# A change to a kernel

A Trainium2 kernel in Tile for eight cores. Each change is traced through the code before it is run; then its result is given, and at the end why.

## The reference

~~~python
import numpy as np
import jax
import jax.numpy as jnp
def _softmax(x, axis=-1):
    return jax.nn.softmax(x, axis=axis)
def _gelu(x):
    return jax.nn.gelu(x, approximate=True)
def _silu(x):
    return jax.nn.silu(x)
def _sigmoid(x):
    return jax.nn.sigmoid(x)
def _layernorm(x, axis=-1, eps=1e-05):
    m = jnp.mean(x, axis=axis, keepdims=True)
    v = jnp.var(x, axis=axis, keepdims=True)
    return (x - m) / jnp.sqrt(v + eps)
def _scatter_add(tgt, idx, src, axis=0):
    return tgt.at[idx].add(src)
def _segment_sum(src, seg, n):
    return jax.ops.segment_sum(src, seg, n)
kernel_name = 'mk_macaron_d1_jaxref_r4_87b581'
def setup_float32(seed: int=0):
    np.random.seed(seed)
    _w = jnp.asarray
    def _L0_attn_setup():
        import jax, jax.numpy as jnp
        import numpy as np
        EPS = 1e-15
        HEAD_DIM = 32
        PAD_VAL = 1.0
        key = jax.random.key(0)
        k1, k2, k3, k4 = jax.random.split(key, 4)
        B, N, C = (2, 1024, 512)
        s = 1.0 / np.sqrt(C).astype(np.float32)
        x = jax.random.normal(k1, (B, N, C), jnp.float32)
        w_qkv = jax.random.normal(k2, (3 * C, C), jnp.float32) * s
        w_proj = jax.random.normal(k3, (C, C), jnp.float32) * s
        b_proj = jax.random.normal(k4, (C,), jnp.float32) * 0.01
        return {'x': x, 'w_qkv': w_qkv, 'w_proj': w_proj, 'b_proj': b_proj}
    _L0_attn_in = _L0_attn_setup()
    def _L0_ffn_setup():
        import jax, jax.numpy as jnp
        import numpy as np
        GROUP_SIZE = 64
        def ternary_quant(w_fp32, g=GROUP_SIZE):
            w = w_fp32.astype(jnp.bfloat16)
            w_g = w.reshape(-1, g)
            scale = jnp.clip(jnp.mean(jnp.abs(w_g), axis=-1, keepdims=True), 1e-08, None)
            q = jnp.clip(jnp.round(w_g / scale), -1, 1)
            w_hat = (q * scale).reshape(w.shape)
            return w + jax.lax.stop_gradient(w_hat - w)
        def rms_norm(x):
            eps = jnp.finfo(x.dtype).eps.astype(jnp.float32)
            xf = x.astype(jnp.float32)
            inv = jax.lax.rsqrt(jnp.mean(xf * xf, axis=-1, keepdims=True) + eps)
            return (xf * inv).astype(x.dtype)
        key = jax.random.key(0)
        k1, k2, k3 = jax.random.split(key, 3)
        B, S, D = (2, 512, 512)
        H = 4 * D
        x = jax.random.normal(k1, (B, S, D), dtype=jnp.float32).astype(jnp.bfloat16)
        w_gate_up = jax.random.normal(k2, (2 * H, D), dtype=jnp.float32) * 0.02
        w_proj = jax.random.normal(k3, (D, H), dtype=jnp.float32) * 0.02
        return {'x': x, 'w_gate_up': w_gate_up, 'w_proj': w_proj}
    _L0_ffn_in = _L0_ffn_setup()
    _d = {'L0_attn_x': _L0_attn_in['x'], 'L0_attn_w_qkv': _L0_attn_in['w_qkv'], 'L0_attn_w_proj': _L0_attn_in['w_proj'], 'L0_attn_b_proj': _L0_attn_in['b_proj'], 'L0_ffn_w_gate_up': _L0_ffn_in['w_gate_up'], 'L0_ffn_w_proj': _L0_ffn_in['w_proj']}
    _x0 = _d['L0_attn_x']
    _d['L0_attn_x'] = jax.random.normal(jax.random.fold_in(jax.random.key(0), 1), (4, 512, 512), dtype=_x0.dtype)
    del _x0
    return _d
def reference_float32(L0_attn_x, L0_attn_w_qkv, L0_attn_w_proj, L0_attn_b_proj, L0_ffn_w_gate_up, L0_ffn_w_proj):
    def _L0_attn_ref(x, w_qkv, w_proj, b_proj):
        import jax, jax.numpy as jnp
        import numpy as np
        EPS = 1e-15
        HEAD_DIM = 32
        PAD_VAL = 1.0
        B, N, C = x.shape
        d = HEAD_DIM
        h = C // d
        qkv = (x @ w_qkv.T).reshape(B, N, 3, C)
        q, k, v = (qkv[:, :, 0], qkv[:, :, 1], qkv[:, :, 2])
        def to_heads(t):
            return t.reshape(B, N, h, d).transpose(0, 2, 3, 1)
        q = jax.nn.relu(to_heads(q))
        k = jax.nn.relu(to_heads(k))
        v = to_heads(v)
        v_pad = jnp.pad(v, ((0, 0), (0, 0), (0, 1), (0, 0)), constant_values=PAD_VAL)
        vk = jnp.einsum('bhen,bhdn->bhed', v_pad, k)
        out = jnp.einsum('bhed,bhdn->bhen', vk, q)
        out = out[:, :, :-1] / (out[:, :, -1:] + EPS)
        out = out.reshape(B, C, N).transpose(0, 2, 1)
        return out @ w_proj.T + b_proj
    def _L0_ffn_ref(x, w_gate_up, w_proj):
        import jax, jax.numpy as jnp
        import numpy as np
        GROUP_SIZE = 64
        def ternary_quant(w_fp32, g=GROUP_SIZE):
            w = w_fp32.astype(jnp.bfloat16)
            w_g = w.reshape(-1, g)
            scale = jnp.clip(jnp.mean(jnp.abs(w_g), axis=-1, keepdims=True), 1e-08, None)
            q = jnp.clip(jnp.round(w_g / scale), -1, 1)
            w_hat = (q * scale).reshape(w.shape)
            return w + jax.lax.stop_gradient(w_hat - w)
        def rms_norm(x):
            eps = jnp.finfo(x.dtype).eps.astype(jnp.float32)
            xf = x.astype(jnp.float32)
            inv = jax.lax.rsqrt(jnp.mean(xf * xf, axis=-1, keepdims=True) + eps)
            return (xf * inv).astype(x.dtype)
        wq_gu = ternary_quant(w_gate_up)
        gu = jnp.einsum('bsd,hd->bsh', x, wq_gu)
        gate, up = jnp.split(gu, 2, axis=-1)
        h = jax.nn.silu(gate) * up
        hn = rms_norm(h)
        wq_p = ternary_quant(w_proj)
        return jnp.einsum('bsh,dh->bsd', hn, wq_p)
    x = L0_attn_x
    x = x + 0.5 * _L0_ffn_ref(_layernorm(x, axis=-1), L0_ffn_w_gate_up, L0_ffn_w_proj)
    x = x + _L0_attn_ref(_layernorm(x, axis=-1), L0_attn_w_qkv, L0_attn_w_proj, L0_attn_b_proj)
    x = x + 0.5 * _L0_ffn_ref(_layernorm(x, axis=-1), L0_ffn_w_gate_up, L0_ffn_w_proj)
    return x
_drawn_inputs = setup_float32
def setup_float32(seed=0):
    import zlib
    import numpy as np
    out = dict(_drawn_inputs(seed))
    spreads = {}
    factors = {'L0_attn_b_proj': 6.522}
    for name, (base, spread) in spreads.items():
        noise = np.random.default_rng([zlib.crc32(name.encode()), seed]).standard_normal(out[name].shape)
        drawn = base * np.exp(spread * noise) if base else spread * noise
        out[name] = jnp.asarray(drawn.astype(out[name].dtype))
    for name, factor in factors.items():
        out[name] = (out[name] * factor).astype(out[name].dtype)
    return out
def setup_inputs():
    return {k: jnp.asarray(v).astype(jnp.bfloat16) for k, v in setup_float32(0).items()}
def reference(**inputs):
    out = reference_float32(**{k: v.astype(jnp.float32) for k, v in inputs.items()})
    return jax.tree.map(lambda v: v.astype(jnp.bfloat16), out)
~~~

## The kernel

This version passes the check below. Lines that stand in the diff are not repeated here, as marked.

~~~python
import numpy as np
import ml_dtypes
from concourse import bass, mybir
from concourse.libnrt import (
    PhysicalAddress,
    get_dma_mask_from_physical,
    logical_to_physical_core_id,
)
BF = mybir.dt.bfloat16
F32 = mybir.dt.float32
# ... lines 11 to 20 stand in the diff
        "L0_ffn_w_gate_up": (("core_a", "core_b", "hbm"), None),
        "L0_ffn_w_proj": (None, ("core_a", "core_b", "hbm")),
        "L0_attn_w_proj": (("core_a", "core_b", "hbm"), None),
    }
def _consts():
# ... lines 26 to 41 stand in the diff
    wpa = ins["L0_attn_w_proj"]
# ... lines 43 to 279 stand in the diff
~~~

## The check

Each version is built for the chip and then run in the instruction-level simulator with its race detector on. The run must end, and the outputs must be finite and agree with the reference within bounds. A version can fail by a data race, a semaphore race, a deadlock, NaN or inf, wrong values, a read of memory that it has not written, or a refusal by the build. The simulator fills memory that was never written with NaN and refuses most reads of bytes that still belong to an earlier tile. Tile gives a tile its slot at its first write; tiles of one tag take their slots in the order in which the code first writes them, while other ready work may be reordered; a deadlock over slots is found when the kernel is built.

## Change 1, to the kernel above

~~~diff
--- before.py
+++ after.py
@@ -11,10 +11,9 @@
 ACT = mybir.ActivationFunctionType
 ALU = mybir.AluOpType
 ENG = mybir.EngineType
-NTOK = 256
-D = 512
 LN_EPS = 1e-5
 RMS_EPS = 1.1920928955078125e-07
+DEN_EPS = 1e-15
 def input_shard_spec():
     return {
         "L0_attn_x": (("core_a", "core_b"), "hbm", None),
@@ -26,16 +25,15 @@
     p = np.arange(128)
     ident = np.eye(128, dtype=np.float32)
     blk64 = (p[:, None] // 64 == p[None, :] // 64) / 128.0
-    mask = np.zeros((128, 132), np.float32)
-    mask[:, :128] = p[:, None] // 32 == p[None, :] // 32
-    mask[:, 128:] = p[:, None] // 32 == np.arange(4)[None, :]
-    return np.concatenate([ident, blk64, mask], axis=1).astype(ml_dtypes.bfloat16)
+    maskh = (p[:, None] // 32 == p[None, :] // 32) * 1.0
+    mask4 = (p[:, None] // 32 == np.arange(4)[None, :]) * 1.0
+    return np.concatenate([ident, blk64, maskh, mask4], axis=1).astype(ml_dtypes.bfloat16)
 def _node_core(arm, rank):
     lg = arm.logical - arm.logical % 8 + rank
     return logical_to_physical_core_id(lg, arm.node_id_4, trn_type="TRN2")
 def kernel(tc, ins, outs):
     nc = tc.nc
-    x = ins["L0_attn_x"].flatten_outer_dims() if hasattr(ins["L0_attn_x"], "flatten_outer_dims") else ins["L0_attn_x"][:, :, :].flatten_outer_dims()
+    x = ins["L0_attn_x"][:, :, :].flatten_outer_dims()
     wgu = ins["L0_ffn_w_gate_up"]
     wpf = ins["L0_ffn_w_proj"]
     wqkv = ins["L0_attn_w_qkv"]
@@ -43,237 +41,425 @@
     bpa = ins["L0_attn_b_proj"]
     out = outs[0][:, :, :].flatten_outer_dims()
     consts_d = nc.inline_tensor(_consts(), name="consts_tab")
+    PE, VE, SE, PO, SP = nc.tensor, nc.vector, nc.scalar, nc.gpsimd, nc.sync
     sb = tc.tile_pool(name="sb", bufs=1)
     wk = tc.tile_pool(name="wk", bufs=2)
     ps = tc.psum_pool(name="ps", bufs=1)
-    with sb as sb, wk as wk, ps as ps:
-        wraw = []
-        for i in range(4):
-            t = sb.tile([128, 512], BF, name=f"wraw{i}")
-            nc.sync.dma_start(out=t[:], in_=wgu[128 * i : 128 * (i + 1), :])
-            wraw.append(t)
+    with sb as sb, wk as wk, ps as ps, tc.manual_schedule():
+        wraw = [sb.tile([128, 512], BF, name=f"wraw{i}") for i in range(4)]
         consts = sb.tile([128, 388], BF, name="consts")
-        nc.scalar.dma_start(out=consts[:], in_=consts_d[:, :])
+        x0 = [sb.tile([128, 512], BF, name=f"x0_{t}") for t in range(2)]
+        wpraw = sb.tile([128, 4, 256], BF, name="wpraw")
+        awraw = [sb.tile([128, 512], BF, name=f"awraw{j}") for j in range(2)]
+        bias_b = sb.tile([128, 512], BF, name="bias_b")
+        SP.dma_start(out=wraw[0][:], in_=wgu[0:128, :])
+        SE.dma_start(out=consts[:], in_=consts_d[:, :])
+        SP.dma_start(out=x0[0][:], in_=x[0:128, :])
+        SE.dma_start(out=x0[1][:], in_=x[128:256, :])
+        for i in range(1, 4):
+            SP.dma_start(out=wraw[i][:], in_=wgu[128 * i : 128 * (i + 1), :])
+        SP.dma_start(out=wpraw[:], in_=wpf.rearrange("(t p) h -> p t h", p=128))
+        pid = SP.partition_id()
+        SP.dma_start(out=awraw[0][:], in_=wqkv[bass.ds(pid * 128, 128), :])
+        SP.dma_start(out=awraw[1][0:64, :], in_=wqkv[bass.ds(pid * 64 + 1024, 64), :])
+        SP.dma_start(out=awraw[1][64:128, :], in_=wpa[:, :])
+        SP.dma_start(out=bias_b[:], in_=bpa[:].unsqueeze(0).to_broadcast([128, 512]))
         ident = consts[:, 0:128]
         blk64 = consts[:, 128:256]
-        mask = consts[:, 256:388]
-        x0 = sb.tile([128, 2, 512], BF, name="x0")
-        nc.scalar.dma_start(out=x0[:], in_=x.rearrange("(t p) f -> p t f", p=128))
-        bias_b = sb.tile([128, 512], BF, name="bias_b")
-        pid = nc.sync.partition_id()
-        wpraw = sb.tile([128, 4, 256], BF, name="wpraw")
-        nc.sync.dma_start(out=wpraw[:], in_=wpf.rearrange("(t p) h -> p t h", p=128))
-        awraw = sb.tile([128, 2, 512], BF, name="awraw")
-        nc.sync.dma_start(out=awraw[:, 0, :], in_=wqkv[bass.ds(pid * 128, 128), :])
-        nc.sync.dma_start(out=awraw[0:64, 1, :], in_=wqkv[bass.ds(pid * 64 + 1024, 64), :])
-        nc.sync.dma_start(out=awraw[64:128, 1, :], in_=wpa[:, :])
-        nc.sync.dma_start(out=bias_b[:], in_=bpa[:].unsqueeze(0).to_broadcast([128, 512]) if hasattr(bpa[:], "to_broadcast") else bpa[:].partition_broadcast(128))
-        ones1 = sb.tile([128, 1], BF, name="ones1")
-        nc.vector.memset(ones1[:], 1.0)
-        mhalf = sb.tile([128, 2], F32, name="mhalf")
-        nc.vector.memset(mhalf[:], -0.5)
-        vaug = sb.tile([128, 2, 4, 132], BF, name="vaug")
-        nc.gpsimd.memset(vaug[:, :, :, 128:132], 1.0)
-        gu_g = [sb.tile([128, 8, 4, 128], BF, name=f"gug{c}") for c in range(4)]
-        gu_m = [sb.tile([128, 4, 128], BF, name=f"gum{c}") for c in range(4)]
+        maskh = consts[:, 256:384]
+        mask4 = consts[:, 384:388]
+        gu_g = [sb.tile([128, 8, 4, 128], BF, name=f"gug{c}") for c in range(1, 4)]
+        gu_m = [sb.tile([128, 4, 128], BF, name=f"gum{c}") for c in range(1, 4)]
+        g0_g = [sb.tile([128, 8, 2, 128], BF, name=f"g0g{h}") for h in range(2)]
+        g0_m = [sb.tile([128, 2, 128], BF, name=f"g0m{h}") for h in range(2)]
         wp_g = [sb.tile([128, 8, 512], BF, name=f"wpg{u}") for u in range(2)]
         wp_m = [sb.tile([128, 512], BF, name=f"wpm{u}") for u in range(2)]
         aw_g = sb.tile([128, 8, 2, 4, 128], BF, name="awg")
         aw_m = sb.tile([128, 2, 4, 128], BF, name="awm")
-        kv_m = sb.tile([128, 4, 132], BF, name="kvm")
-        kv_p = sb.tile([128, 4, 132], BF, name="kvp")
-        o_m = [sb.tile([128, 512], BF, name=f"om{t}") for t in range(2)]
-        o_g = [sb.tile([128, 8, 512], BF, name=f"og{t}") for t in range(2)]
-        nc.gpsimd.memset(kv_p[:], 0.0)
-        for t in range(2):
-            nc.gpsimd.memset(o_g[t][:], 0.0)
-        shared = [t[:] for t in gu_g + wp_g + [aw_g, kv_p] + o_g]
-        PE, VE, SE, PO = nc.tensor, nc.vector, nc.scalar, nc.gpsimd
-        with tc.collective(replica_groups=[list(range(8))], shared_outs=shared, sems=10) as cc:
+        kv_m = sb.tile([128, 4, 33], BF, name="kvm")
+        kv_p = sb.tile([128, 4, 33], BF, name="kvp")
+        o_m = [sb.tile([128, 512], BF, name="om0")] + [sb.tile([128, 256], BF, name=f"om1{h}") for h in range(2)]
+        o_g = [sb.tile([128, 8, 512], BF, name="og0")] + [sb.tile([128, 8, 256], BF, name=f"og1{h}") for h in range(2)]
+        warm = sb.tile([128, 512], BF, name="warm")
+        ones1 = sb.tile([128, 1], BF, name="ones1")
+        mhalf = sb.tile([128, 2], F32, name="mhalf")
+        dum = sb.tile([128, 1], F32, name="dum")
+        vaug = sb.tile([128, 2, 16, 33], BF, name="vaug")
+        PO.memset(warm[:], 0.0)
+        VE.memset(ones1[:], 1.0)
+        VE.memset(mhalf[:], -0.5)
+        VE.memset(dum[:], 0.0)
+        for t in range(3):
+            VE.memset(o_g[t][:], 0.0)
+        PO.memset(vaug[:, :, :, 32:33], 1.0)
+        SE.activation(dum[:], dum[:], ACT.Silu)
+        def mm_bank():
+            return ps.tile([128, 512], F32, name="mm", tag="mm", bufs=4)
+        def tp_bank():
+            return ps.tile([128, 4, 128], BF, name="tp", tag="tp", bufs=2)
+        def warm_up(n):
+            wb = ps.tile([128, 512], F32, name="big", tag="big", bufs=1)
+            for _ in range(n):
+                PE.matmul(wb[:], lhsT=warm[:, 0:128], rhs=warm[:], start=True, stop=True)
+        shared = [t[:] for t in gu_g + g0_g + wp_g + [aw_g, kv_p] + o_g]
+        with tc.collective(replica_groups=[list(range(8))], shared_outs=shared, sems=12) as cc:
             sems = list(cc.sems)
             def gather(dst, src, k):
-                inc = cc.remote_dma_broadcast_einops(
-                    dst, src, remote_sem=sems[k], repeat="R p f -> S p R f"
-                )
+                inc = cc.remote_dma_broadcast_einops(dst, src, remote_sem=sems[k], repeat="R p f -> S p R f")
                 cc.wait_inc(sems[k], inc, acquire=[dst])
-            def quant(dst, wT, n, S, tag):
-                ab = wk.tile([128, 512], BF, name="q_ab")
-                sg = wk.tile([128, 512], BF, name="q_sg")
-                SE.activation(ab[:, :n], wT, ACT.Abs, scale=2.0)
-                SE.activation(sg[:, :n], wT, ACT.Sign)
-                return ab, sg
-            def quant_fin(dst, ab, sg, Sp, n):
-                sc = wk.tile([128, 512], BF, name="q_sc")
-                m = wk.tile([128, 512], BF, name="q_m")
-                tt = wk.tile([128, 512], BF, name="q_t")
-                VE.tensor_scalar(sc[:, :n], Sp, 1e-8, None, ALU.max)
-                PO.tensor_tensor(tt[:, :n], sg[:, :n], sc[:, :n], ALU.mult)
-                VE.tensor_tensor(m[:, :n], ab[:, :n], sc[:, :n], ALU.is_gt)
-                VE.tensor_tensor(dst, m[:, :n], tt[:, :n], ALU.mult)
-            def gu_chunk(c):
-                n, p0, src = 128, 0, wraw[c]
-                wT = ps.tile([128, 4, 128], BF, name="tp", tag="tp", bufs=2)
+            def q_abs(tp, n):
+                ab = wk.tile([128, 512], BF, name="q_ab", tag="q_ab", bufs=4)
+                SE.activation(ab[:, :n], tp, ACT.Abs, scale=2.0)
+                return ab
+            def q_sgn(tp, n):
+                sg = wk.tile([128, 512], BF, name="q_sg", tag="q_sg", bufs=4)
+                SE.activation(sg[:, :n], tp, ACT.Sign)
+                return sg
+            def q_mean(ab, n):
+                S = ps.tile([128, 512], F32, name="big", tag="big", bufs=1)
+                PE.matmul(S[:, :n], lhsT=blk64, rhs=ab[:, :n], start=True, stop=True)
+                return S
+            def q_fin(dst, S, ab, sg, n):
+                sc = wk.tile([128, 512], BF, name="q_sc", tag="q_sc", bufs=2)
+                u = wk.tile([128, 512], BF, name="q_u", tag="q_u", bufs=2)
+                v = wk.tile([128, 512], BF, name="q_v", tag="q_v", bufs=2)
+                VE.tensor_scalar(sc[:, :n], S[:, :n], 1e-8, None, ALU.max)
+                VE.tensor_tensor(v[:, :n], sg[:, :n], sc[:, :n], ALU.mult)
+                VE.tensor_tensor(u[:, :n], ab[:, :n], sc[:, :n], ALU.is_gt)
+                VE.tensor_tensor(dst, u[:, :n], v[:, :n], ALU.mult)
+            def flat(ap):
+                return ap.rearrange("p k n -> p (k n)")
+            def gu_T(c):
+                tp = tp_bank()
                 for k in range(4):
-                    PE.transpose(wT[:, k], src[p0 : p0 + n, 128 * k : 128 * (k + 1)], ident[p0 : p0 + n, p0 : p0 + n])
-                ab, sg = quant(None, wT[:].rearrange("p k n -> p (k n)"), 4 * n, None, c)
-                Sp = ps.tile([128, 512], F32, name="mm", tag="mm", bufs=3)
-                PE.matmul(Sp[:, : 4 * n], lhsT=blk64, rhs=ab[:, : 4 * n], start=True, stop=True)
-                quant_fin(gu_m[c][:].rearrange("p k n -> p (k n)"), ab, sg, Sp[:, : 4 * n], 4 * n)
-                gather(gu_g[c][:].rearrange("p R k n -> p R (k n)"), gu_m[c][:].rearrange("p k n -> p (k n)"), c)
-            def layernorm_T(src, xnT, t):
-                st = wk.tile([128, 6], F32, name="ln_st")
-                mv = wk.tile([128, 2], F32, name="ln_mv")
-                rs = wk.tile([128, 2], F32, name="ln_rs")
-                xn = wk.tile([128, 512], BF, name="ln_xn")
-                VE.bn_stats(st[:], src)
-                VE.bn_aggr(mv[:], st[:])
-                VE.tensor_scalar(rs[:, 0:1], mv[:, 1:2], LN_EPS, None, ALU.add)
-                PO.tensor_tensor(rs[:, 1:2], rs[:, 0:1], mhalf[:, 0:1], ALU.pow)
-                VE.tensor_scalar(xn[:], src, mv[:, 0:1], rs[:, 1:2], ALU.subtract, ALU.mult)
-                return xn
-            def ln_transpose(xn, xnT, t, eng):
-                tp = ps.tile([128, 4, 128], BF, name="tp", tag="tp", bufs=2)
+                    PE.transpose(tp[:, k], wraw[c][:, 128 * k : 128 * (k + 1)], ident)
+                return flat(tp[:])
+            def wp_T(u):
+                tp = tp_bank()
+                for t in range(4):
+                    PE.transpose(tp[:, t], wpraw[:, t, 128 * u : 128 * (u + 1)], ident)
+                return flat(tp[:])
+            def ln_stats(srcs):
+                st = wk.tile([128, 2, 6], F32, name="ln_st", tag="ln_st", bufs=4)
+                for i, s in enumerate(srcs):
+                    VE.bn_stats(st[:, i, :], s)
+                return st
+            def ln_aggr(st, n):
+                mv = wk.tile([128, 2], F32, name="ln_mv", tag="ln_mv", bufs=4)
+                VE.bn_aggr(mv[:], st[:, 0:n, :])
+                return mv
+            def ln_rstd(mv):
+                rs = wk.tile([128, 1], F32, name="ln_rs", tag="ln_rs", bufs=4)
+                ve = wk.tile([128, 1], F32, name="ln_ve", tag="ln_ve", bufs=4)
+                VE.tensor_scalar(ve[:], mv[:, 1:2], LN_EPS, None, ALU.add)
+                PO.tensor_tensor(rs[:], ve[:], mhalf[:, 0:1], ALU.pow)
+                return rs, ve
+            def transpose4(src):
+                tp = tp_bank()
                 for k in range(4):
-                    PE.transpose(tp[:, k], xn[:, 128 * k : 128 * (k + 1)], ident)
-                if eng == "act":
-                    SE.activation(xnT[:, :, 128 * t : 128 * (t + 1)], tp[:], ACT.Copy)
-                else:
-                    VE.tensor_copy(xnT[:, :, 128 * t : 128 * (t + 1)], tp[:])
-            def gu_weights(i, k):
+                    PE.transpose(tp[:, k], src[:, 128 * k : 128 * (k + 1)], ident)
+                return tp
+            def gu_w(j, R, k):
+                if j == 0:
+                    g = g0_g[k // 2]
+                    return g[:, R, k % 2, :], g[:, R + 4, k % 2, :]
+                return gu_g[j - 1][:, R, k, :], gu_g[j - 1][:, R + 4, k, :]
+            def wp_w(i):
                 j, R = i // 4, i % 4
-                return gu_g[j][:, R, k, :], gu_g[j][:, R + 4, k, :]
-            def ffn_unit(i, xnT, hT, ssp):
-                gp = ps.tile([128, 512], F32, name="mm", tag="mm", bufs=3)
-                for half in range(2):
-                    for k in range(4):
+                return wp_g[j % 2][:, 2 * R + j // 2, :]
+            def unit_mm(bank, i, xnT, ks, tok=slice(0, 256), half_w=256, off=0):
+                for h in range(2):
+                    for k in ks:
                         PE.matmul(
-                            gp[:, 256 * half : 256 * (half + 1)],
-                            lhsT=gu_weights(i, k)[half],
-                            rhs=xnT[:, k, :],
+                            bank[:, 256 * h + off : 256 * h + off + half_w],
+                            lhsT=gu_w(i // 4, i % 4, k)[h],
+                            rhs=xnT[:, k, tok],
                             start=(k == 0),
                             stop=(k == 3),
+                            skip_group_check=True,
                         )
-                sl = wk.tile([128, 256], BF, name="f_sl")
-                SE.activation(sl[:], gp[:, 0:256], ACT.Silu)
-                VE.tensor_tensor(hT[:, i, :], gp[:, 256:512], sl[:], ALU.mult)
-                sq = wk.tile([128, 256], BF, name="f_sq")
-                PO.tensor_tensor(sq[:], hT[:, i, :], hT[:, i, :], ALU.mult)
+            def unit_post(bank, hT_dst):
+                sl = wk.tile([128, 256], BF, name="f_sl", tag="f_sl", bufs=3)
+                SE.activation(sl[:], bank[:, 0:256], ACT.Silu)
+                VE.tensor_tensor(hT_dst, bank[:, 256:512], sl[:], ALU.mult)
+                sq = wk.tile([128, 256], BF, name="f_sq", tag="f_sq", bufs=4)
+                PO.tensor_tensor(sq[:], hT_dst, hT_dst, ALU.mult)
                 return sq
-            def ffn_ss(i, sq, ssp):
+            def rms_inv(ssp, n):
+                iv = wk.tile([128, 2], F32, name="f_iv", tag="f_iv", bufs=4)
+                inv = wk.tile([128, 2], F32, name="f_inv", tag="f_inv", bufs=4)
+                VE.tensor_scalar(iv[:, :n], ssp, 4.0 / 2048.0, 4.0 * RMS_EPS, ALU.mult, ALU.add)
+                PO.tensor_tensor(inv[:, :n], iv[:, :n], mhalf[:, :n], ALU.pow)
+                return inv
+            warm_up(6)
+            tps = []
+            for h in range(2):
+                tp = tp_bank()
+                for k in range(2):
+                    PE.transpose(tp[:, k], wraw[0][:, 128 * (2 * h + k) : 128 * (2 * h + k + 1)], ident)
+                tps.append(flat(tp[:, 0:2, :]))
+            abs0 = [q_abs(tps[h], 256) for h in range(2)]
+            S0 = ps.tile([128, 512], F32, name="big", tag="big", bufs=1)
+            sg0 = [q_sgn(tps[h], 256) for h in range(2)]
+            Sm = [None, None]
+            for h in range(2):
+                Sm[h] = mm_bank()
+                PE.matmul(Sm[h][:, 0:256], lhsT=blk64, rhs=abs0[h][:, 0:256], start=True, stop=True)
+            st = [ln_stats([x0[t][:]]) for t in range(2)]
+            mv = [ln_aggr(st[t], 1) for t in range(2)]
+            rs = [ln_rstd(mv[t])[0] for t in range(2)]
+            xn = [wk.tile([128, 512], BF, name="ln_xn", tag="ln_xn", bufs=2) for t in range(2)]
+            q_fin(flat(g0_m[0][:]), Sm[0], abs0[0], sg0[0], 256)
+            gather(g0_g[0][:].rearrange("p R k n -> p R (k n)"), flat(g0_m[0][:]), 0)
+            for t in range(2):
+                VE.tensor_scalar(xn[t][:], x0[t][:], mv[t][:, 0:1], rs[t][:], ALU.subtract, ALU.mult)
+            q_fin(flat(g0_m[1][:]), Sm[1], abs0[1], sg0[1], 256)
+            gather(g0_g[1][:].rearrange("p R k n -> p R (k n)"), flat(g0_m[1][:]), 1)
+            tp = gu_T(1)
+            ab, sg = q_abs(tp, 512), q_sgn(tp, 512)
+            S1 = q_mean(ab, 512)
+            xnT1 = sb.tile([128, 4, 256], BF, name="xnT1")
+            for t in range(2):
+                tpx = transpose4(xn[t])
+                SE.activation(xnT1[:, :, 128 * t : 128 * (t + 1)], tpx[:], ACT.Copy)
+            q_fin(flat(gu_m[0][:]), S1, ab, sg, 512)
+            gather(gu_g[0][:].rearrange("p R k n -> p R (k n)"), flat(gu_m[0][:]), 2)
+            def prep_gu(c):
+                tp = gu_T(c)
+                return q_abs(tp, 512), q_sgn(tp, 512)
+            def fin_gu(c, ab, sg):
+                S = q_mean(ab, 512)
+                q_fin(flat(gu_m[c - 1][:]), S, ab, sg, 512)
+                gather(gu_g[c - 1][:].rearrange("p R k n -> p R (k n)"), flat(gu_m[c - 1][:]), c + 1)
+            def prep_wp(u):
+                tp = wp_T(u)
+                return q_abs(tp, 512), q_sgn(tp, 512)
+            def fin_wp(u, ab, sg):
+                S = q_mean(ab, 512)
+                q_fin(wp_m[u][:], S, ab, sg, 512)
+                gather(wp_g[u][:], wp_m[u][:], 5 + u)
+            def prep_aw():
+                for j in range(2):
+                    tp = tp_bank()
+                    for k in range(4):
+                        PE.transpose(tp[:, k], awraw[j][:, 128 * k : 128 * (k + 1)], ident)
+                    SE.activation(aw_m[:, j], tp[:], ACT.Copy)
+                gather(aw_g[:].rearrange("p R j k n -> p R (j k n)"), aw_m[:].rearrange("p j k n -> p (j k n)"), 7)
+            hT1 = sb.tile([128, 16, 256], BF, name="hT1")
+            ssp = ps.tile([128, 2], F32, name="ss", tag="ss", bufs=1)
+            pend = []
+            def ss1(i, sq):
                 for t in range(2):
                     PE.matmul(ssp[:, t : t + 1], lhsT=sq[:, 128 * t : 128 * (t + 1)], rhs=ones1[:], start=(i == 0 and t == 0), stop=(i == 15), skip_group_check=True)
-            def ffn(xnT, resid, dst, name):
-                hT = sb.tile([128, 16, 256], BF, name="hT_" + name)
-                ssp = ps.tile([128, 2], F32, name="ss", tag="ss", bufs=1)
-                prev = None
-                for i in range(16):
-                    sq = ffn_unit(i, xnT, hT, ssp)
-                    if prev is not None:
-                        ffn_ss(i - 1, prev, ssp)
-                    prev = sq
-                inv = wk.tile([128, 2, 2], F32, name="f_inv")
-                for t in range(2):
-                    op = ps.tile([128, 512], F32, name="mm", tag="mm", bufs=3)
-                    for i in range(16):
-                        PE.matmul(op[:], lhsT=hT[:, i, 128 * t : 128 * (t + 1)], rhs=wp_g[(i // 4) % 2][:, 2 * (i % 4) + i // 8, :], start=(i == 0), stop=(i == 15))
-                        if t == 0 and i == 3:
-                            ffn_ss(15, prev, ssp)
-                            VE.tensor_scalar(inv[:, 0, :], ssp[:], 4.0 / 2048.0, 4.0 * RMS_EPS, ALU.mult, ALU.add)
-                            PO.tensor_tensor(inv[:, 1, :], inv[:, 0, :], mhalf[:], ALU.pow)
-                    VE.scalar_tensor_tensor(dst(t), op[:], inv[:, 1, t : t + 1], resid(t), ALU.mult, ALU.add)
-                    yield t
-            gu_chunk(0)
-            xnT1 = sb.tile([128, 4, 256], BF, name="xnT1")
-            xns = [layernorm_T(x0[:, t, :], xnT1, t) for t in range(2)]
-            gu_chunk(1)
-            for t in range(2):
-                ln_transpose(xns[t], xnT1, t, "act")
-            for c in range(2, 4):
-                gu_chunk(c)
-            for u in range(2):
-                wT = ps.tile([128, 4, 128], BF, name="tp", tag="tp", bufs=2)
-                for t in range(4):
-                    PE.transpose(wT[:, t], wpraw[:, t, 128 * u : 128 * u + 128], ident)
-                ab, sg = quant(None, wT[:].rearrange("p k n -> p (k n)"), 512, None, u)
-                Sp = ps.tile([128, 512], F32, name="mm", tag="mm", bufs=3)
-                PE.matmul(Sp[:], lhsT=blk64, rhs=ab[:], start=True, stop=True)
-                quant_fin(wp_m[u][:], ab, sg, Sp[:], 512)
-                gather(wp_g[u][:], wp_m[u][:], 4 + u)
-            for j in range(2):
-                tp = ps.tile([128, 4, 128], BF, name="tp", tag="tp", bufs=2)
-                for k in range(4):
-                    PE.transpose(tp[:, k], awraw[:, j, 128 * k : 128 * (k + 1)], ident)
-                SE.activation(aw_m[:, j], tp[:], ACT.Copy)
-            gather(aw_g[:].rearrange("p R j k n -> p R (j k n)"), aw_m[:].rearrange("p j k n -> p (j k n)"), 6)
-            x1 = sb.tile([128, 2, 512], F32, name="x1")
-            x1b = sb.tile([128, 2, 512], F32, name="x1b")
-            xnTa = sb.tile([128, 4, 256], BF, name="xnTa")
+            def post1(bank, i):
+                pend.append((i, unit_post(bank, hT1[:, i, :])))
+                if len(pend) > 2:
+                    ss1(*pend.pop(0))
+            a2 = prep_gu(2)
+            banks = [mm_bank() for _ in range(4)]
+            for i in range(4):
+                unit_mm(banks[i], i, xnT1, (0, 1))
+            a3 = prep_gu(3)
+            for i in range(4):
+                unit_mm(banks[i], i, xnT1, (2, 3))
+                post1(banks[i], i)
+                if i == 0:
+                    fin_gu(2, *a2)
+            nxt = {4: lambda: fin_gu(3, *a3), 5: lambda: w0.extend(prep_wp(0)), 7: lambda: fin_wp(0, *w0),
+                   8: lambda: w1.extend(prep_wp(1)), 10: lambda: fin_wp(1, *w1), 12: prep_aw}
+            w0, w1 = [], []
+            for i in range(4, 16):
+                b = mm_bank()
+                unit_mm(b, i, xnT1, range(4))
+                post1(b, i)
+                if i in nxt:
+                    nxt[i]()
+            x1 = [sb.tile([128, 512], BF, name=f"x1_{t}") for t in range(2)]
+            x1b = [sb.tile([128, 512], BF, name=f"x1b_{t}") for t in range(2)]
+            op0 = mm_bank()
+            for i in range(16):
+                PE.matmul(op0[:], lhsT=hT1[:, i, 0:128], rhs=wp_w(i), start=(i == 0), stop=(i == 15))
+                if i in (3, 6):
+                    ss1(*pend.pop(0))
+            inv = rms_inv(ssp[:], 2)
+            VE.scalar_tensor_tensor(x1[0][:], op0[:], inv[:, 0:1], x0[0][:], ALU.mult, ALU.add)
+            xc = [wk.tile([128, 512], BF, name="ln_xn", tag="ln_xn", bufs=2) for t in range(2)]
+            rst = [None, None]
+            ept = [None, None]
+            xcT = sb.tile([128, 4, 256], BF, name="xcT")
+            def attn_ln(t, st, n):
+                mv = ln_aggr(st, n)
+                VE.tensor_scalar(xc[t][:], x1[t][:], mv[:, 0:1], None, ALU.subtract)
+                rs, ve = ln_rstd(mv)
+                ep = wk.tile([128, 1], F32, name="a_ep", tag="a_ep", bufs=4)
+                VE.scalar_tensor_tensor(ep[:], ve[:], DEN_EPS, rs[:], ALU.mult, ALU.mult)
+                rst[t], ept[t] = rs, ep[:]
+                PO.tensor_tensor(x1b[t][:], x1[t][:], bias_b[:], ALU.add)
+            attn_ln(0, ln_stats([x1[0][:]]), 1)
+            op1 = [mm_bank(), mm_bank()]
+            for i in range(16):
+                PE.matmul(op1[0][:, 0:256], lhsT=hT1[:, i, 128:256], rhs=wp_w(i)[:, 0:256], start=(i == 0), stop=(i == 15))
+            for i in range(16):
+                PE.matmul(op1[1][:, 0:256], lhsT=hT1[:, i, 128:256], rhs=wp_w(i)[:, 256:512], start=(i == 0), stop=(i == 15))
+            tpx = transpose4(xc[0])
+            SE.activation(xcT[:, :, 0:128], tpx[:], ACT.Copy)
+            st1 = wk.tile([128, 2, 6], F32, name="ln_st", tag="ln_st", bufs=4)
+            for h in range(2):
+                hs = slice(256 * h, 256 * (h + 1))
+                VE.scalar_tensor_tensor(x1[1][:, hs], op1[h][:, 0:256], inv[:, 1:2], x0[1][:, hs], ALU.mult, ALU.add)
+                VE.bn_stats(st1[:, h, :], x1[1][:, hs])
+            attn_ln(1, st1, 2)
             Ksb = sb.tile([128, 2, 512], BF, name="Ksb")
-            kvp = ps.tile([128, 4, 256], F32, name="kvps", tag="big", bufs=1)
+            kvp = ps.tile([128, 4, 33], F32, name="big", tag="big", bufs=1)
             def attn_kv(t):
                 tok = slice(128 * t, 128 * (t + 1))
-                kp = ps.tile([128, 512], F32, name="mm", tag="mm", bufs=3)
+                kp = mm_bank()
                 for k in range(4):
-                    PE.matmul(kp[:], lhsT=xnTa[:, k, tok], rhs=aw_g[:, 4:8, 0, k, :], start=(k == 0), stop=(k == 3))
-                SE.activation(Ksb[:, t, :], kp[:], ACT.Relu)
-                vp = ps.tile([128, 512], F32, name="mm", tag="mm", bufs=3)
+                    PE.matmul(kp[:], lhsT=xcT[:, k, tok], rhs=aw_g[:, 4:8, 0, k, :], start=(k == 0), stop=(k == 3))
+                SE.activation(Ksb[:, t, :], kp[:], ACT.Relu, scale=rst[t][:])
+                vp = mm_bank()
                 for k in range(4):
-                    PE.matmul(vp[:], lhsT=xnTa[:, k, tok], rhs=aw_g[:, :, 1, k, 0:64], start=(k == 0), stop=(k == 3))
-                VE.tensor_copy(vaug[:, t, :, 0:128], vp[:].rearrange("p (g e) -> p g e", g=4))
+                    PE.matmul(vp[:], lhsT=xcT[:, k, tok], rhs=aw_g[:, :, 1, k, 0:64], start=(k == 0), stop=(k == 3))
+                VE.tensor_scalar(vaug[:, t, :, 0:32], vp[:].rearrange("p (g e) -> p g e", e=32), rst[t][:], None, ALU.mult)
             def attn_kvstate(t):
                 for g in range(4):
-                    PE.matmul(kvp[:, g, 0:132], lhsT=Ksb[:, t, 128 * g : 128 * (g + 1)], rhs=vaug[:, t, g, :], start=(t == 0 and g % 2 == 0), stop=(t == 1), skip_group_check=True)
-            for t in ffn(xnT1, lambda t: x0[:, t, :], lambda t: x1[:, t, :], "a"):
-                xn = layernorm_T(x1[:, t, :], xnTa, t)
-                PO.tensor_tensor(x1b[:, t, :], x1[:, t, :], bias_b[:], ALU.add)
-                ln_transpose(xn, xnTa, t, "act")
-                attn_kv(t)
-            for t in range(2):
-                attn_kvstate(t)
-            mask_b = mask.unsqueeze(1).to_broadcast([128, 4, 132])
-            VE.tensor_tensor(kv_m[:], kvp[:, :, 0:132], mask_b, ALU.mult)
+                    for h in range(4):
+                        hd = 4 * g + h
+                        PE.matmul(kvp[32 * h : 32 * h + 32, g, :], lhsT=Ksb[:, t, 32 * hd : 32 * hd + 32], rhs=vaug[:, t, hd, :], start=(t == 0), stop=(t == 1), skip_group_check=True, tile_position=(0, 32 * h))
+            qT = sb.tile([128, 4, 256], BF, name="qT")
+            def attn_q(g):
+                qp = mm_bank()
+                for k in range(4):
+                    PE.matmul(qp[:, 0:256], lhsT=aw_g[:, g, 0, k, :], rhs=xcT[:, k, :], start=(k == 0), stop=(k == 3))
+                SE.activation(qT[:, g, :], qp[:, 0:256], ACT.Relu)
+            attn_kv(0)
+            tpx = transpose4(xc[1])
+            SE.activation(xcT[:, :, 128:256], tpx[:], ACT.Copy)
+            attn_kv(1)
+            attn_kvstate(0)
+            attn_q(0)
+            attn_kvstate(1)
+            SE.activation(kv_m[:], kvp[:], ACT.Copy)
             for arm in tc.SwitchCoreId([ENG.Pool], n=512):
                 ph = _node_core(arm, arm.logical % 8)
                 pa = PhysicalAddress.from_phys(_node_core(arm, (arm.logical % 8) ^ 1))
                 m = get_dma_mask_from_physical(ph, pa.phys)
-                cc.remote_dma(kv_p[:], kv_m[:], remote_sem=sems[7], pid=pa.pnc, routing_id=pa.rid, dma_engine_mask=m)
-            cc.wait_inc(sems[7], 16, acquire=[kv_p[:]])
-            qT = sb.tile([128, 4, 256], BF, name="qT")
-            for g in range(4):
-                qp = ps.tile([128, 512], F32, name="mm", tag="mm", bufs=3)
-                for k in range(4):
-                    PE.matmul(qp[:, 0:256], lhsT=aw_g[:, g, 0, k, :], rhs=xnTa[:, k, :], start=(k == 0), stop=(k == 3))
-                SE.activation(qT[:, g, :], qp[:, 0:256], ACT.Relu)
-            kvs = sb.tile([128, 4, 132], BF, name="kvs")
-            VE.tensor_tensor(kvs[:], kv_m[:], kv_p[:], ALU.add)
-            x2 = sb.tile([128, 2, 512], F32, name="x2")
+                cc.remote_dma(kv_p[:], kv_m[:], remote_sem=sems[8], pid=pa.pnc, routing_id=pa.rid, dma_engine_mask=m)
+            cc.wait_inc(sems[8], 16, acquire=[kv_p[:]])
+            for g in range(1, 4):
+                attn_q(g)
+            kvb = [sb.tile([128, 4, 132], BF, name=f"kvb{s}") for s in range(2)]
+            def kv_blocks(s, kv):
+                VE.tensor_tensor(
+                    kvb[s][:, :, 0:128].rearrange("p g (h e) -> p g h e", h=4),
+                    kv[:, :, 0:32].unsqueeze(2).to_broadcast([128, 4, 4, 32]),
+                    maskh.rearrange("p (h e) -> p h e", h=4).unsqueeze(1).to_broadcast([128, 4, 4, 32]),
+                    ALU.mult,
+                )
+                VE.tensor_tensor(
+                    kvb[s][:, :, 128:132],
+                    kv[:, :, 32:33].to_broadcast([128, 4, 4]),
+                    mask4.unsqueeze(1).to_broadcast([128, 4, 4]),
+                    ALU.mult,
+                )
+            nm = [mm_bank() for t in range(2)]
+            dnp = ps.tile([128, 2, 16], F32, name="ss", tag="ss", bufs=1)
+            def num_den(t, s):
+                tok = slice(128 * t, 128 * (t + 1))
+                for g in range(4):
+                    PE.matmul(nm[t][:, 128 * g : 128 * (g + 1)], lhsT=qT[:, g, tok], rhs=kvb[s][:, g, 0:128], start=(s == 0), stop=(s == 1), skip_group_check=True)
+                    PE.matmul(dnp[:, t, 4 * g : 4 * g + 4], lhsT=qT[:, g, tok], rhs=kvb[s][:, g, 128:132], start=(s == 0), stop=(s == 1), skip_group_check=True)
+            kv_blocks(0, kv_m)
+            for t in range(2):
+                num_den(t, 0)
+            kv_blocks(1, kv_p)
+            for t in range(2):
+                num_den(t, 1)
+            on = [wk.tile([128, 512], BF, name="a_on", tag="a_on", bufs=2) for t in range(2)]
+            for t in range(2):
+                dn = wk.tile([128, 2, 16], F32, name="a_dn", tag="a_dn", bufs=2)
+                VE.tensor_scalar(dn[:, 0], dnp[:, t], ept[t], None, ALU.add)
+                VE.reciprocal(dn[:, 1], dn[:, 0])
+                VE.tensor_tensor(
+                    on[t][:].rearrange("p (h e) -> p h e", e=32),
+                    nm[t][:].rearrange("p (h e) -> p h e", e=32),
+                    dn[:, 1].unsqueeze(2).to_broadcast([128, 16, 32]),
+                    ALU.mult,
+                )
+            x2 = [sb.tile([128, 512], BF, name=f"x2_{t}") for t in range(2)]
             xnT2 = sb.tile([128, 4, 256], BF, name="xnT2")
             outT = sb.tile([128, 4, 256], BF, name="outT")
+            pps = []
             for t in range(2):
                 tok = slice(128 * t, 128 * (t + 1))
-                npx = ps.tile([128, 4, 256], F32, name="kvps", tag="big", bufs=1)
-                for g in range(4):
-                    PE.matmul(npx[:, g, 0:132], lhsT=qT[:, g, tok], rhs=kvs[:, g, :], start=True, stop=True, skip_group_check=True)
-                dn = wk.tile([128, 2, 4, 4], F32, name="a_dn")
-                VE.tensor_scalar(dn[:, 0], npx[:, :, 128:132], 1e-15, None, ALU.add)
-                VE.reciprocal(dn[:, 1], dn[:, 0])
-                on = wk.tile([128, 4, 4, 32], BF, name="a_on")
-                VE.tensor_tensor(on[:], npx[:, :, 0:128].rearrange("p g (h e) -> p g h e", h=4), dn[:, 1].unsqueeze(3).to_broadcast([128, 4, 4, 32]), ALU.mult)
-                ln_transpose(on[:].rearrange("p g h e -> p (g h e)"), outT, t, "act")
-                pp = ps.tile([128, 512], F32, name="mm", tag="mm", bufs=3)
-                for k in range(4):
-                    PE.matmul(pp[:], lhsT=outT[:, k, tok], rhs=aw_g[:, :, 1, k, 64:128], start=(k == 0), stop=(k == 3))
-                VE.tensor_tensor(x2[:, t, :], pp[:], x1b[:, t, :], ALU.add)
-                xn = layernorm_T(x2[:, t, :], xnT2, t)
-                ln_transpose(xn, xnT2, t, "act")
-            for t in ffn(xnT2, lambda t: x2[:, t, :], lambda t: o_m[t][:], "b"):
+                tpx = transpose4(on[t])
+                SE.activation(outT[:, :, tok], tpx[:], ACT.Copy)
+                pp = [mm_bank(), mm_bank()]
+                for h in range(2):
+                    for k in range(4):
+                        PE.matmul(pp[h][:, 0:256], lhsT=outT[:, k, tok], rhs=aw_g[:, 4 * h : 4 * h + 4, 1, k, 64:128], start=(k == 0), stop=(k == 3))
+                pps.append(pp)
+            xn2 = []
+            for t in range(2):
+                tok = slice(128 * t, 128 * (t + 1))
+                st = wk.tile([128, 2, 6], F32, name="ln_st", tag="ln_st", bufs=4)
+                for h in range(2):
+                    hs = slice(256 * h, 256 * (h + 1))
+                    VE.tensor_tensor(x2[t][:, hs], pps[t][h][:, 0:256], x1b[t][:, hs], ALU.add)
+                    VE.bn_stats(st[:, h, :], x2[t][:, hs])
+                mv = ln_aggr(st, 2)
+                rs, _ = ln_rstd(mv)
+                xn = wk.tile([128, 512], BF, name="ln_xn", tag="ln_xn", bufs=2)
+                VE.tensor_scalar(xn[:], x2[t][:], mv[:, 0:1], rs[:], ALU.subtract, ALU.mult)
+                tpx = transpose4(xn)
+                SE.activation(xnT2[:, :, tok], tpx[:], ACT.Copy)
+            def send(src, k):
                 for arm in tc.SwitchCoreId([ENG.Pool], n=512):
                     me = arm.logical % 8
                     ph = _node_core(arm, me)
                     p0 = _node_core(arm, 0)
                     pa = PhysicalAddress.from_phys(p0)
-                    cc.remote_dma(o_g[t][:, me], o_m[t][:], remote_sem=sems[8 + t], pid=pa.pnc, routing_id=pa.rid, dma_engine_mask=get_dma_mask_from_physical(ph, p0))
+                    cc.remote_dma(o_g[k][:, me], src, remote_sem=sems[9 + k], pid=pa.pnc, routing_id=pa.rid, dma_engine_mask=get_dma_mask_from_physical(ph, p0))
                     if me == 0:
                         tot = sum(bin(get_dma_mask_from_physical(_node_core(arm, q), p0)).count("1") for q in range(8))
-                        cc.wait_inc(sems[8 + t], tot, acquire=[o_g[t][:]])
-                nc.sync.dma_start(out=out.rearrange("(r t p) f -> t p r f", r=8, t=2)[t], in_=o_g[t][:])
+                        cc.wait_inc(sems[9 + k], tot, acquire=[o_g[k][:]])
+            outv = out.rearrange("(r t p) f -> t p r f", r=8, t=2)
+            def gu2(t):
+                tok = slice(128 * t, 128 * (t + 1))
+                hT = sb.tile([128, 16, 128], BF, name=f"hT2_{t}")
+                ssp = ps.tile([128, 1], F32, name="ss", tag="ss", bufs=1)
+                pend = []
+                def ss(i, sq):
+                    for a in range(2):
+                        PE.matmul(ssp[:], lhsT=sq[:, 128 * a : 128 * (a + 1)], rhs=ones1[:], start=(i + a == 0), stop=(i + a == 15), skip_group_check=True)
+                for i in range(0, 16, 2):
+                    b = mm_bank()
+                    for a in range(2):
+                        unit_mm(b, i + a, xnT2, range(4), tok=tok, half_w=128, off=128 * a)
+                    pend.append((i, unit_post(b, hT[:, i : i + 2, :].rearrange("p a n -> p (a n)"))))
+                    if len(pend) > 2:
+                        ss(*pend.pop(0))
+                return hT, ssp, pend, ss
+            hT, ssp, pend, ss = gu2(0)
+            op = mm_bank()
+            for i in range(16):
+                PE.matmul(op[:], lhsT=hT[:, i, :], rhs=wp_w(i), start=(i == 0), stop=(i == 15))
+                if i in (3, 6):
+                    ss(*pend.pop(0))
+            inv = rms_inv(ssp[:], 1)
+            VE.scalar_tensor_tensor(o_m[0][:], op[:], inv[:, 0:1], x2[0][:], ALU.mult, ALU.add)
+            send(o_m[0][:], 0)
+            SP.dma_start(out=outv[0], in_=o_g[0][:])
+            hT, ssp, pend, ss = gu2(1)
+            op = [mm_bank(), mm_bank()]
+            for h in range(2):
+                hs = slice(256 * h, 256 * (h + 1))
+                for i in range(16):
+                    PE.matmul(op[h][:, 0:256], lhsT=hT[:, i, :], rhs=wp_w(i)[:, hs], start=(i == 0), stop=(i == 15))
+                    if h == 0 and i in (5, 10):
+                        ss(*pend.pop(0))
+                if h == 0:
+                    inv = rms_inv(ssp[:], 1)
+                VE.scalar_tensor_tensor(o_m[1 + h][:], op[h][:, 0:256], inv[:, 0:1], x2[1][:, hs], ALU.mult, ALU.add)
+                send(o_m[1 + h][:], 1 + h)
+                SP.dma_start(out=outv[1][:, :, hs], in_=o_g[1 + h][:])
~~~

### Trace

1. The hunks, in order.
 - Constants: `NTOK` and `D` go, `DEN_EPS` comes. `_consts` keeps 388 columns (128+128+128+4).
 - Setup: loads are reordered and split, `tc.manual_schedule()` is added, chunk 0 of gate/up is split into `g0_g`/`g0_m`, `kv_m`/`kv_p` shrink to [128,4,33], `o_g` becomes three tiles, and the memset of `kv_p` is removed.
 - PSUM tags: `mm` 4 bufs, `tp` 2, `big` 1, `ss` 1. Semaphores go from 10 to 12.
 - FFN 1: units 0 to 3 are computed in two passes over k. RMS sums are delayed through `pend`.
 - Attention: LN scale is folded into K and V, KV state is kept per head with `tile_position`, and numerator and denominator are accumulated over own and partner state.
 - FFN 2 runs per token tile, and the output is sent in three pieces.

2. PSUM space. `mm` tiles are 512 fp32, one bank each, so 4 banks. `tp` is 4×128 bf16 = 1 KiB, padded to a bank, so 2. `big` holds at most 512 fp32 (`kvp` is 132 fp32), 1. `ss` is 1. The total is 8 of 8 banks, so it fits.

3. Does a `mm` slot get reused before its reader is issued? `banks` takes four, and each is read by `post1` before unit 4 asks for a slot. `op0` then `op1` take three, and `op0` is read before. `nm` takes two, read by the `on` multiply before `pps` takes four. `pps` is read by VE before `gu2` allocates. No engine waits on a later instruction of its own here. `S0` is never written, so by first-write allocation it takes no slot.

4. Semaphores. Gathers use 0, 1, 2 for the two halves of chunk 0 and chunk 1, then `c + 1` = 3, 4, then 5, 6, 7. The pair exchange uses 8, and `send` uses 9+0, 9+1, 9+2 = 11. All are distinct and below 12.

5. Is `kv_p` read unwritten now that its memset is gone? The partner's `cc.remote_dma(kv_p[:], kv_m[:], ...)` covers all [128,4,33], and `cc.wait_inc(sems[8], 16, acquire=[kv_p[:]])` precedes `kv_blocks(1, kv_p)`. `vaug` column 32 comes from Pool and columns 0:32 from VE. `o_g` keeps its memsets, which cover the cores that receive nothing. This closes.

6. Algebra of the folded LN. K and V each carry rstd and q carries none. q lacks its token's rstd in both numerator and denominator, so the epsilon must be divided by rstd: `ve * DEN_EPS * rs` = 1e-15·sqrt(ve). This agrees. `wp_w(i)` picks `2 * R + j // 2`, with j//2 = i//8, the old index.

7. How do `start` bits behave in the two-pass units? `unit_mm(banks[i], i, xnT1, (0, 1))` writes, for unit 0:
 - h=0 columns 0:256, k=0 `start=True`: bits of the bank cleared, columns 0:256 set.
 - h=0 k=1: accumulates.
 - h=1 columns 256:512, k=0 `start=True`: the bank is cleared again, then 256:512 set.
 - h=1 k=1: accumulates.
 The Trainium skill's PSUM page states that a first_mm matmul clears the written bits over the whole 2 KiB bank on every quadrant written, and that a later matmul without it overwrites where the bit is clear.

8. The second pass `unit_mm(banks[i], i, xnT1, (2, 3))` begins with h=0, k=2, `start=False`. Columns 0:256 have clear bits, so the k=0 and k=1 partial sum is overwritten; k=3 then adds. The gate half holds only input features 256 to 511. For h=1 the bits are set and all four k add up. The same holds for i = 1, 2, 3, each in its own bank. Units 4 to 15 run `range(4)` per half, so each group ends before the next start; those are right.

9. Could the checker clear only the addressed columns, making this harmless? The old lines answer: `start=(t == 0 and g % 2 == 0)` puts two g per bank and gives the odd g no start, and `start=(i == 0 and t == 0)` for `ssp` gives column 1 none. In reused banks those pass only if one start clears the whole bank. So the clear is by bank. `skip_group_check=True` is set on the new matmuls, so the group check does not refuse them.

10. KV state. `attn_kvstate(0)` runs g = 0..3 with `start=(t == 0)`, each h in quadrant h. In quadrant h, g=0 starts and sets columns 0:33, then g=1 starts and clears them, and so on; after g=3 only columns 99:132 have bits. `attn_kvstate(1)` with no start overwrites g = 0, 1, 2 and adds only g = 3. Twelve of sixteen heads lose the first 128 tokens.

11. Numerator and denominator. `num_den(0, 0)` starts at every g in `nm[0]`, leaving bits only on columns 384:512. `num_den(0, 1)` overwrites g = 0, 1, 2 with the partner's state alone. `dnp` keeps both t in one bank, so after s=0 only t=1, g=3 has bits, and everything else is overwritten at s=1. For t=0, g=3 the numerator is a full sum while the denominator is only the partner's, so that ratio comes out about twice too large.

12. Does any of this become NaN or a read of unwritten bytes? Every column is written before it is read; overwriting leaves finite values, and denominators are sums of relu products plus a positive epsilon, ordinarily positive. The second FFN's pairs in `gu2` run each 128-column group to its end, so they are right.

13. Size of the error. A quarter of the hidden units of FFN 1 have gates from half of the contraction, and attention mixes partial states, including ratios near twofold. These are not rounding-size errors.

14. Ranking. Nothing found stops the build or orders accesses wrongly: slots, semaphores and first writes closed. The lost partial sums in steps 8, 10 and 11 occur on every schedule, without an error being raised. The forecast is a run that ends with finite but wrong outputs.

Verdict before the run: it gives wrong values (chance of passing: 5 in 100).

### Result

The version gave wrong values.

~~~text
AssertionError: relative error 1.192340e-01 > 2e-2
assert 0.11923404057396454 < 0.02
~~~

## Trying a fix

Steps 8, 10 and 11 found it. The relative error 1.192340e-01 against the bound 2e-2 is the size step 13 expected from dropped partial sums. The repair tried here gives each open bank and quadrant only one start, before any partial sum is written there.

~~~diff
--- before.py
+++ after.py
@@ -175,5 +175,5 @@
                             lhsT=gu_w(i // 4, i % 4, k)[h],
                             rhs=xnT[:, k, tok],
-                            start=(k == 0),
+                            start=(h == 0 and k == 0),
                             stop=(k == 3),
                             skip_group_check=True,
@@ -326,5 +326,5 @@
                     for h in range(4):
                         hd = 4 * g + h
-                        PE.matmul(kvp[32 * h : 32 * h + 32, g, :], lhsT=Ksb[:, t, 32 * hd : 32 * hd + 32], rhs=vaug[:, t, hd, :], start=(t == 0), stop=(t == 1), skip_group_check=True, tile_position=(0, 32 * h))
+                        PE.matmul(kvp[32 * h : 32 * h + 32, g, :], lhsT=Ksb[:, t, 32 * hd : 32 * hd + 32], rhs=vaug[:, t, hd, :], start=(t == 0 and g == 0), stop=(t == 1), skip_group_check=True, tile_position=(0, 32 * h))
             qT = sb.tile([128, 4, 256], BF, name="qT")
             def attn_q(g):
@@ -368,6 +368,6 @@
                 tok = slice(128 * t, 128 * (t + 1))
                 for g in range(4):
-                    PE.matmul(nm[t][:, 128 * g : 128 * (g + 1)], lhsT=qT[:, g, tok], rhs=kvb[s][:, g, 0:128], start=(s == 0), stop=(s == 1), skip_group_check=True)
-                    PE.matmul(dnp[:, t, 4 * g : 4 * g + 4], lhsT=qT[:, g, tok], rhs=kvb[s][:, g, 128:132], start=(s == 0), stop=(s == 1), skip_group_check=True)
+                    PE.matmul(nm[t][:, 128 * g : 128 * (g + 1)], lhsT=qT[:, g, tok], rhs=kvb[s][:, g, 0:128], start=(s == 0 and g == 0), stop=(s == 1), skip_group_check=True)
+                    PE.matmul(dnp[:, t, 4 * g : 4 * g + 4], lhsT=qT[:, g, tok], rhs=kvb[s][:, g, 128:132], start=(s == 0 and t == 0 and g == 0), stop=(s == 1), skip_group_check=True)
             kv_blocks(0, kv_m)
             for t in range(2):
~~~

One start clears the bank; every later group first meets clear bits on its own columns, overwrites, then adds. `kvp` keeps four starts, one per quadrant, which relies on the clear stopping at the quadrant. In `gu2` the start of `a` = 1 clears only bits of finished columns. No tile, semaphore or slot changes. The remaining risk is a second value error hidden behind the first, since more tensors are now bf16; the algebra recounts cleanly, so a pass is likely. Chance of passing: 90 in 100.

The patched version passed the check.

The pass confirms that the extra starts caused the wrong values; no run tested the three sites apart, and the patched version was not run on a chip. The patch cures the fault: the open sums now accumulate instead of being overwritten. Only `start=` arguments change, so it adds no order and gives up neither an overlap nor a part of the change. The printed code shows no further place to mend.

## Why change 1 failed

The deciding rule is on the Trainium skill's PSUM page: a matmul with the first flag clears the written bits over the whole 2 KiB bank in each quadrant it writes, and a later one without it overwrites where the bit is clear.

Before the change `ffn_unit` ran each half through all four k before the next start, `kvp` gave its odd `g` no start, and `npx` had no sum left open. The page gives the behaviour as measured on trn2, without an error, so a chip would give wrong numbers too.

The trace in hindsight. Steps 7 and 8 decided it; 10 and 11 found the other sites, and the patched version changes all of them. These four steps hold. Step 9 inferred from the old starts that the simulator clears by bank, as the PSUM page states for the chip. Its doubt, whether the checker clears only a start's own columns, is settled by the two runs: with such a clear the extra starts would have been harmless, yet removing them made the version pass. Step 11's ratio "about twice too large" is an estimate, not run.

To carry over. When a change leaves several accumulation groups open in one PSUM bank, or splits a contraction into passes, list which matmul in each bank and quadrant sets the first flag, and check that no later one sets it before every open sum there is finished.
